# A change to a kernel

A Trainium2 kernel in raw Bass. Each change is traced through the code before it is run; then its result is given, and at the end why.

## The inputs

From the reference program:

~~~python
kernel_name = 'mk_gnn_resnorm_d4_gnn_r64_3a9c32'
~~~

The reference program's inputs, by name, type and shape:

~~~text
x: float32 [100000, 32]
src: int32 [25000]
dst: int32 [25000]
edge_type_86: int32 [25000]
edge_weight: float32 [25000]
L1_gnn_w: float32 [4, 32, 32]
L1_gnn_fc_w: float32 [1, 64]
L1_gnn_fc_b: float32 [1]
L1_gnn_bias: float32 [32]
L2_gnn_weight: float32 [16, 32, 32]
L2_gnn_w_comp: float32 [86, 16]
L2_gnn_self_loop_weight: float32 [32, 32]
L2_gnn_A1_w: float32 [32, 32]
L2_gnn_A1_b: float32 [32]
L2_gnn_A2_w: float32 [32, 32]
L2_gnn_A2_b: float32 [32]
L2_gnn_rel_emb: float32 [86, 32]
~~~

## The kernel

This version passes the check below. Parts that the changes do not touch are left out, as marked.

~~~python
from contextlib import ExitStack, contextmanager
import concourse.bass as bass
from concourse import mybir
ALU = mybir.AluOpType
ACT = mybir.ActivationFunctionType
AX = mybir.AxisListType
F32 = mybir.dt.float32
F16 = mybir.dt.float16
BF16 = mybir.dt.bfloat16
I32 = mybir.dt.int32
P = 128
BIG = 1.0e30
EPS = 1e-5
class Steps:
    def __init__(self, eng, sem, trips=None):
        self.eng, self.sem, self.n, self.off, self.trips, self.dyn = eng, sem, 0, None, trips, 0
    def plus(self, a, b):
        return b if a is None else a + b
    def do(self, ins):
        ins.then_inc(self.sem, 1)
        self.n += 1
    def wait(self, behind=0):
        v = self.off
        if self.dyn:
            v = self.plus(v, self.trips * self.dyn)
        self.eng.wait_ge(self.sem, self.plus(v, self.n - behind))
    def seq(self, ins):
        self.do(ins)
        self.wait()
# ... lines 30 to 47 left out
def gnn_resnorm(nc, x, src, dst, etype, eweight, w1, fc_w, fc_b, bias1, w2, w_comp, w_self, A1w, A1b, A2w, A2b,
                rel_emb, out):
    N, D = x.shape
    E = src.shape[0]
    T = -(-E // P)
    EP = P * T
    LASTV = E - (P - 1) * T
# ... lines 55 to 57 left out
    NB_COL = 256
    NA_CH = -(-(N + 1) // (NB_COL * P))
    HB_COL = 784
    HH = HB_COL // 2
    HA_CH = -(-(N + 1) // (HB_COL * P))
# ... lines 63 to 78 left out
    OOB = 2 * N
    NODE_P = 125
    NROWS = N // NODE_P
    CH = 20
    CR = NROWS // CH
    GT = 4
    NG = T // GT
    assert K_STEPS - 4 == ROUNDS - 1 and T % (2 * U) == 0 and T % GT == 0 and D == 32 and NROWS % CH == 0 and NG % 2 == 1
    ctx = ExitStack()
    with ctx:
        sb = lambda name, shape, dt=F32: ctx.enter_context(nc.sbuf_tensor(name, shape, dt))
        sem = lambda name: ctx.enter_context(nc.semaphore(name))
# ... lines 91 to 105 left out
        XS = sb("XS", [P, T * D])
        XD, YW, SW = sb("XD", [P, T * D]), sb("YW", [P, CW * D]), sb("SW", [P, CW * D])
        Y, S = YW[:, 0:T * D], SW[:, 0:T * D]
# ... lines 109 to 111 left out
        XS3, XD3, Y3, S3 = v3(XS[:, :]), v3(XD[:, :]), v3(Y[:, :]), v3(S[:, :])
        SRD, SRS = RB[:, 0:CW * D], YW[:, 0:CW * D]
        SA = YW[:, 0:CW * D]
# ... lines 115 to 122 left out
        srci, dsti, etyi = e_i("srci"), e_i("dsti"), e_i("etyi")
        ew = e_f("ew")
        srcf, dstf = e_f("srcf"), e_f("dstf")
        rows0 = sb("rows0", [P, LW], I32)
        tmpi, moved = rows0[:, 0:T], dsti
# ... lines 128 to 130 left out
        xsi, xdi = e_i("xsi"), e_i("xdi")
        act0 = e_f("act0")
        osi, odi = xsi, etyi
# ... lines 134 to 153 left out
        AW = NA_CH * P
# ... lines 155 to 164 left out
        ohaT, rhi, rlo = [half(AW), half(AW)], [half(NB_COL), half(NB_COL)], [half(NB_COL), half(NB_COL)]
# ... lines 166 to 221 left out
        ety16 = sb("ety16", [P, T], F16)
# ... lines 223 to 238 left out
        car = sb("car", [P, D])
        tl = sb("tl", [P, D])
        RC = 2 * U
        sq_s = RB[:, 0:2 * RC * D]
        roots = sb("roots", [P, 2 * RC])
        u_all = sb("u_all", [P, 2 * NH * D])
        spare = SW[:, 4 * T:4 * T + 4 * CR * D]
        assert 4 * T + 4 * CR * D <= CW * D
        nxs = (sb("nx", [P, CR * D])[:, :], YW[:, at + GT * P:at + GT * P + CR * D])
        assert at + GT * P + CR * D <= CW * D
        node_x = [spare[:, b * CR * D:(b + 1) * CR * D] for b in range(4)]
        node_buf = lambda h, k: spare[0:NODE_P, bass.ds(h * (2 * CR * D) + k * (CR * D), CR * D)]
        node_sq = (Y[0:NODE_P, 0:CR * D], nxs[1][0:NODE_P, :])
        node_row = [bank[6 + b][0:NODE_P, 0:CR] for b in range(2)]
        dupay, drow = nxs[0][:, 0:CW * 4], nxs[0][:, CW * 4:CW * 4 + LW].bitcast(I32)
        si = drow
        assert CW * 4 + LW <= CR * D
        sq_p = prods[:, :, :].rearrange("p a b -> p (a b)")
        wide_prods = (sq_p, nxs[0][:, 0:1024])
# ... lines 258 to 264 stand in the diff
        s_ztab = sem("zero_rows_written")
        s_const = sem("pool_constants_ready")
        s_ids = sem("indices_digits_masks_ready")
        s_slot = sem("ring_slot_ready")
        s_land = [sem(f"landed{h}") for h in range(2)]
        s_xs, s_ns, s_xd = sem("x_src_landed"), sem("degrees_landed"), sem("x_dst_landed")
        s_rank = sem("rank_steps")
        s_tick = [sem(f"tick_{e}") for e in ("pool", "act", "dve", "pe", "sp")]
        s_oh, s_ohi = sem("low_onehots_ready"), sem("high_onehots_ready")
        s_hfar = sem("high_distances_ready")
        s_ohu = sem("onehots_used")
        s_hist = sem("histogram_done")
        s_tot = sem("totals_ready")
        s_base = sem("bases_ready")
        s_nt = sem("node_table_ready")
        s_ntw = sem("node_table_written")
        s_dve = sem("dve_steps")
        s_ohT = sem("onehots_transposed")
        s_ohTc = sem("transposed_copied")
# ... lines 284 to 301 left out
        s_nout = sem("node_chunk_written")
# ... lines 303 to 308 left out
        s_srt = [[sem(f"sorted_{side}_moved{h}") for h in range(2)] for side in ("dst", "src")]
        s_sget = [[sem(f"sorted_{side}_landed{h}") for h in range(2)] for side in ("dst", "src")]
# ... lines 311 to 338 left out
        s_held, s_heldw = sem("held_row_ready"), sem("held_row_written")
        s_sqw, s_sqr, s_rtw, s_rtr = sem("square_wanted"), sem("square_ready"), sem("root_of_half_wanted"), sem("root_of_half_ready")
        s_full = sem("sums_by_edge_ready")
        s_fullw = sem("sums_by_edge_written")
        s_expz = sem("zeros_ready")
        s_expzw = sem("zeros_written")
        s_exp = sem("list_values_scattered")
        s_expl = sem("list_values_loaded")
        s_stg = [None, sem("group_staged")]
        s_xtp = [None, sem("group_transposed")]
        s_xtc = [None, sem("transposed_group_copied")]
        s_xy, s_xyu = sem("relation_terms_ready"), sem("relation_terms_used")
        s_self = sem("self_loop_terms_copied")
        s_ret = sem("types_transposed")
        s_rab = sem("type_distances_ready")
        s_roh = sem("type_onehots_ready")
        s_rmm = sem("relation_rows_ready")
        s_rcp = sem("relation_rows_copied")
# ... lines 357 to 363 stand in the diff
        edges = lambda a: a[0:(P - 1) * T].rearrange("(p t) -> p t", t=T)
# ... lines 365 to 370 stand in the diff
            return LAND * (ROUNDS * n + i + 1)
        def list_slot_count(a, b, n):
            return b * 2 + 1 + n_times(n, a, 2)
        def n_times(n, a, per):
            return 0 if isinstance(a, int) and a == 0 else n * a * per
        def list_dma(pool, v, n, a, b, w, table, scatter=False):
            with pool.Fori(0, n) as i:
                for h in range(2):
                    pool.wait_ge(s_lslot[v], i * 2 + (list_slot_count(a, b, n) + h))
                    pool.sem_inc(s_tick[0], 1)
                    for j in range(CU):
                        off = bass.IndirectOffsetOnAxis(ap=cidx[:, h, j:j + 1], axis=0)
                        row = cring[:, h, j * w:(j + 1) * w]
                        if scatter:
                            pool.indirect_dma_start(out=table, out_offset=off, in_=row, in_offset=None,
                                                    bounds_check=EP - 1, oob_is_err=False).then_inc(s_lland[v][h], 16)
                        else:
                            pool.indirect_dma_start(out=row, out_offset=None, in_=table,
# ... lines 389 to 404 left out
        def gather_edges(pool, table, idx, dest, w, landed, columns=range(T)):
            for t in columns:
                pool.indirect_dma_start(out=dest[:, t * w:(t + 1) * w], out_offset=None, in_=table,
                                        in_offset=bass.IndirectOffsetOnAxis(ap=idx[:, t:t + 1], axis=0)
                                        ).then_inc(landed, 16)
        RG, CREDIT = RC // GT, 2
        MSG0 = CREDIT * GT
        def done(g):
            return g + (CREDIT + 1)
        def free(g, j):
            return g + (CREDIT if j == 0 else CREDIT - 1)
        def groups(eng, body, round_end=None):
            with eng.Fori(0, ROUNDS - 1) as i:
                for j in range(RG):
                    body(i * RG + j, j, False)
                if round_end:
                    round_end(i)
            for j in range(RG):
                body((ROUNDS - 1) * RG + j, j, j == RG - 1)
        def cols(tile, i, h, w=1):
            return tile[:, bass.ds(i * (2 * U * w) + h * U * w, U * w)]
# ... lines 426 to 434 stand in the diff
                sp.dma_start(wcat[32 * j:32 * j + 32, :].rearrange("i (h o) -> i h o", h=NH),
                             w1.rearrange("h i o -> i h o")).then_inc(s_w, 16)
                with nc.allow_non_contiguous_dma(reason="transposed 32 x 32 weights"):
                    sp.dma_start(aw[32 * j:32 * j + 32, 0:D], A1w.rearrange("o i -> i o")).then_inc(s_w, 16)
                    sp.dma_start(aw[32 * j:32 * j + 32, D:2 * D], A2w.rearrange("o i -> i o")).then_inc(s_w, 16)
                sp.dma_start(aw[32 * j:32 * j + 32, 2 * D:3 * D], w_self).then_inc(s_w, 16)
            sp.dma_start(wsd[:, :], fc_w[0, :].partition_broadcast(P)).then_inc(s_w, 16)
            sp.dma_start(b_bias[:, :], bias1.partition_broadcast(P)).then_inc(s_w, 16)
            sp.dma_start(b_b1[:, :], A1b.partition_broadcast(P)).then_inc(s_w, 16)
            sp.dma_start(b_b2[:, :], A2b.partition_broadcast(P)).then_inc(s_w, 16)
            sp.dma_start(b_fcb[:, :], fc_b.partition_broadcast(P)).then_inc(s_w, 16)
            for j in range(4):
                sp.dma_start(wf[32 * j:32 * j + 32, :].rearrange("i (b o) -> i b o", b=NB),
                             w2.rearrange("b i o -> i b o")).then_inc(s_bd, 16)
            sp.wait_ge(s_zr, 1)
            for tab in (agg_d, att_d, rgcn_d, full_d, *list_d, x1_d):
                sp.dma_start(tab[ZROW:ZROW + 1, :], zrow[0:1, 0:tab.shape[1]]).then_inc(s_ztab, 16)
            sp.dma_start(pay_d[ZROW:ZROW + 1, :], zrow4[:, :]).then_inc(s_ztab, 16)
# ... lines 453 to 471 left out
            def node_store(c, b=0):
                sp.wait_ge(s_nok, c + 1)
                sp.sem_inc(s_tick[4], 1)
                sp.dma_start(node_rows(out, c), node_x[b][0:NODE_P, :]).then_inc(s_nout, 16)
            def node_stored(c):
                sp.wait_ge(s_nout, c * 16 + 16)
                sp.sem_inc(s_tick[4], 1)
            def node_next(c, b, n=CH):
# ... lines 480 to 488 left out
            with sp.Fori(0, CH // 4 - 1) as m:
                for b in range(4):
                    node_next(m * 4 + b, b)
            for b in range(4):
                node_next(CH - 4 + b, b, None)
            def fetch_moves(n, idx, dest, moved_s, landed_s, k=0, ahead_of_last=None):
# ... lines 495 to 497 left out
                def rows(h, at_, landed):
# ... lines 499 to 503 left out
                with sp.Fori(1, n) as i:
                    for h in range(2):
                        rows(h, i * width + (h * CU * D - width), (n * (16 * CU) + i * (16 * CU)) if k else i * (16 * CU))
# ... lines 507 to 509 left out
                for h in range(2):
                    rows(h, n * width + (h * CU * D - width), n * (16 * CU * (k + 1)))
            def put_moves(n, idx, rows, w, staged_s, put_s):
                def stage(h, i):
                    sp.dma_start(aidx[:, h, 0:CU], idx[:, bass.ds(i * (2 * CU) + h * CU, CU)]).then_inc(staged_s[h], 16)
                    sp.dma_start(ring[:, h, 0:CU * w], rows[:, bass.ds(i * (2 * CU * w) + h * (CU * w), CU * w)]
# ... lines 516 to 591 left out
        def _(pool):
            pool.memset(ident[:, :], 0.0).then_inc(s_const, 1)
            pool.memset(ones[:, :], 1.0).then_inc(s_const, 1)
            pool.memset(up[:, :], 1.0).then_inc(s_const, 1)
            pool.memset(low[:, :], 1.0).then_inc(s_const, 1)
            pool.iota(iota_h[:, :], pattern=[[1, NA_CH * P]], base=0, channel_multiplier=0,
                      allow_small_or_imprecise_dtypes=True).then_inc(s_const, 1)
            pool.wait_ge(s_const, 5)
            pool.affine_select(out=ident[:, :], in_=ident[:, :], compare_op=ALU.not_equal, fill=1.0, base=0,
                               pattern=[[-1, P]], channel_multiplier=1).then_inc(s_const, 1)
            pool.affine_select(out=up[:, :], in_=up[:, :], compare_op=ALU.is_gt, fill=0.0, base=0,
                               pattern=[[1, P]], channel_multiplier=-1).then_inc(s_const, 1)
            pool.affine_select(out=low[:, :], in_=low[:, :], compare_op=ALU.is_gt, fill=0.0, base=0,
                               pattern=[[-1, P]], channel_multiplier=1).then_inc(s_const, 1)
            pool.iota(iota_w, pattern=[[1, HB_COL]], base=0, channel_multiplier=0,
                      allow_small_or_imprecise_dtypes=True).then_inc(s_const, 1)
            pool.iota(ramp_c[:, :], pattern=[[-1, LW]], base=CW, channel_multiplier=0,
                      allow_small_or_imprecise_dtypes=True).then_inc(s_const, 1)
            pool.iota(pb[:, 0:1], pattern=[[1, 1]], base=0, channel_multiplier=CW,
                      allow_small_or_imprecise_dtypes=True).then_inc(s_const, 1)
            pool.iota(pneg[:, :], pattern=[[1, 1]], base=0, channel_multiplier=-1,
                      allow_small_or_imprecise_dtypes=True).then_inc(s_const, 1)
# ... lines 614 to 622 stand in the diff
            pool.wait_ge(s_trips[0], 1)
            n0 = pool.value_load(trips_i[0][0:1, 0:1], min_val=1, max_val=CW // (2 * CU))
            pool.wait_ge(s_fullw, 16)
            list_dma(pool, 0, n0, 0, 0, TW, full_d[:, :])
            gather_edges(pool, x[:, :], xdi, XD, D, s_xd, range(XD_EARLY, XD_MID))
            pool.wait_ge(s_payw, 16)
            pool.wait_ge(s_trips[1], 1)
            n1 = pool.value_load(trips_i[1][0:1, 0:1], min_val=1, max_val=CW // (2 * CU))
            list_dma(pool, 1, n1, 0, 0, 4, pay_d[:, :])
            gather_edges(pool, x[:, :], xdi, XD, D, s_xd, range(XD_MID, T))
            pool.wait_ge(s_ltabw[0], n0 * 16)
            pool.sem_inc(s_tick[0], 1)
            def fetch_rows(n, table, moved_s, landed_s, k=0):
                with pool.Fori(0, n) as i:
                    for h in range(2):
                        pool.wait_ge(moved_s[h], (n * 32 + (i * 32 + 16)) if k else (i * 32 + 16))
                        pool.sem_inc(s_tick[0], 1)
                        for j in range(CU):
# ... lines 641 to 656 left out
            def put_trips(idx, rows, w, table, staged_s, put_s, last):
                part = lambda i, h, n: slice((2 * i + h) * n, (2 * i + h + 1) * n) if isinstance(i, int) else (
                    bass.ds(i * (2 * n) + h * n, n))
                def trip(i, first=False):
                    for h in range(2):
# ... lines 662 to 665 left out
                        pool.tensor_copy(out=ring[:, h, 0:CU * w], in_=rows[:, part(i, h, CU * w)]).then_inc(staged_s, 1)
# ... lines 667 to 739 left out
            def out_src_slot(n, b):
                pool.wait_ge(s_oslot, n + 1)
                pool.sem_inc(s_tick[0], 1)
                for t in range(U):
                    pool.indirect_dma_start(out=out[:, :], out_offset=bass.IndirectOffsetOnAxis(
                        ap=oidx[:, b, t:t + 1], axis=0), in_=oring[b][:, t * D:(t + 1) * D], in_offset=None,
                        bounds_check=N - 1, oob_is_err=False).then_inc(s_oland[b], 16)
            pool.wait_ge(s_nout, 16 * CH)
# ... lines 748 to 752 left out
            dma_pass(pool, PASS_OUT_DST, D, out[:, :], scatter=True, limit=N - 1)
            pool.wait_ge(s_held, 1)
            pool.indirect_dma_start(out=out[:, :], out_offset=bass.IndirectOffsetOnAxis(ap=cidx[:, 0, 0:1], axis=0),
                                    in_=y4[:, 0, :], in_offset=None, bounds_check=N - 1, oob_is_err=False
# ... lines 757 to 767 left out
        def _(dve):
# ... lines 769 to 771 left out
            st.do(V.memset(srci[:, :], N))
            st.do(V.memset(dsti[:, :], N))
            st.do(V.memset(etyi[:, :], 0))
            st.do(V.memset(ew[:, :], 0.0))
            st.do(V.memset(relf[:, :], 0.0))
            st.wait()
            dve.sem_inc(s_pad, 1)
            st.do(V.memset(zrow[:, :], 0.0))
            st.do(V.memset(zrow4[:, :], 0.0))
            st.do(V.memset(RB[:, 0:CW * D], 0.0))
            st.do(V.memset(nxs[0][:, 0:CW * 4], -1.0))
            st.wait()
            st.do(V.memset(zrow[:, D:D + 1], float(ZROW)))
            st.do(V.memset(zrow4[:, 0:1], float(ZROW)))
            st.do(V.memset(zrow4[:, 2:3], -1.0))
            st.do(V.memset(zrow4[:, 3:4], float(OOB)))
            for k, none in enumerate((ZROW, 0, -1, -1)):
                st.do(V.memset(none4[:, k:k + 1], float(none)))
            st.wait()
            dve.sem_inc(s_zr, 1)
            dve.sem_inc(s_expz, 1)
            st.do(V.memset(roots[:, :], 1.0))
            st.do(V.memset(bd1[:, :], 0.0))
            st.do(V.memset(bdy[:, :], 0.0))
            st.do(V.memset(bdm[:, :], 0.0))
            for kind, (_, eps) in ROOTS.items():
# ... lines 798 to 808 stand in the diff
            def digits(key, a, b):
                st.seq(V.tensor_scalar(a[:, :], key[:, :], 0.5, 1.0 / HB_COL, ALU.add, ALU.mult))
                st.seq(V.tensor_scalar(a[:, :], a[:, :], -0.5, MAGIC, ALU.add, ALU.add))
                st.seq(V.tensor_scalar(a[:, :], a[:, :], -MAGIC, -1.0, ALU.add, ALU.mult))
                st.seq(V.scalar_tensor_tensor(out=b[:, :], in0=a[:, :], scalar=float(HB_COL), in1=key[:, :], op0=ALU.mult,
                                              op1=ALU.add))
            digits(dstf, a_d, b_d)
            digits(srcf, a_s, b_s)
            dve.sem_inc(s_ids, 1)
            dve.wait_ge(s_const, 13)
            st.do(V.tensor_copy(ident_h[:, :], ident[:, :]))
            st.do(V.memset(emask[:, 0:3 * P], 1.0))
            st.do(V.tensor_copy(emask[:, 3 * P:4 * P], low[:, :]))
            st.wait()
            dve.sem_inc(s_ids, 1)
            with dve.Fori(0, NG) as i:
                for j in range(4):
                    col = lambda t: t[:, bass.ds(i * 4 + j, 1)]
# ... lines 827 to 849 left out
            dve.wait_ge(s_base, 1)
            st.do(V.tensor_copy(base[:, :, :], bank[4][:, 0:2 * HA_CH].rearrange("p (k c) -> p k c", k=2)))
            st.do(V.tensor_copy(tot[:, :, :], bank[5][:, 0:2 * HA_CH].rearrange("p (k c) -> p k c", k=2)))
            st.wait()
            for c in range(1, HA_CH):
                for e in range(c):
                    st.seq(V.tensor_tensor(base[:, :, c:c + 1], base[:, :, c:c + 1], tot[:, :, e:e + 1], ALU.add))
            for k in range(2):
                for c in range(HA_CH):
                    st.do(V.tensor_scalar(hc(IC, k, c), hc(IC, k, c), base[:, k, c:c + 1], float(-1 - ZROW), ALU.add,
                                          ALU.add))
            st.wait()
            dve.wait_ge(s_expzw, 16 * ZERO_DMAS)
            nt = NTB.rearrange("p (n f) -> p n f", f=4)
            for k in range(2):
                h, e = HC[:, k * TB:(k + 1) * TB], IC[:, k * TB:(k + 1) * TB]
                st.do(V.tensor_copy(nt[:, :, 2 * k + 1], h))
                st.seq(V.scalar_tensor_tensor(out=e, in0=h, scalar=0.0, in1=e, op0=ALU.is_gt, op1=ALU.mult))
# ... lines 868 to 873 stand in the diff
            st.seq(V.tensor_scalar(bm[:, :], bm[:, :], -1.0 / D, None, ALU.mult))
            st.seq(V.tensor_scalar(bc[:, :], b_bias[:, :], bm[:, 0:1], None, ALU.add))
            def root():
                dve.sem_inc(s_ri, 1)
                st.n += 1
                st.wait()
                dve.sem_inc(tick, 1)
            wide = lambda t: t.unsqueeze(2).to_broadcast([NODE_P, CR, D])
            def node_pair(m, h):
                x3 = [v3(node_buf(h, k)) for k in range(2)]
                q3 = [v3(node_sq[k]) for k in range(2)]
                row = node_row
                def squares_seen(k, phase):
                    dve.wait_ge(s_sqr, m * 8 + h * 4 + (2 * phase + k + 1))
                    dve.sem_inc(tick, 1)
                def roots_seen(k, phase):
                    dve.wait_ge(s_rtr, m * 8 + h * 4 + (2 * phase + k + 1))
                    dve.sem_inc(tick, 1)
# ... lines 892 to 899 left out
                    squares_seen(k, 0)
                    st.seq(V.tensor_reduce(row[k], q3[k], AX.X, ALU.add))
                    dve.sem_inc(s_rtw, 1)
                for k in range(2):
                    roots_seen(k, 0)
                    st.seq(V.reciprocal(row[k], row[k]))
                    st.seq(V.tensor_tensor(x3[k], x3[k], wide(row[k]), ALU.mult))
                    st.seq(V.tensor_tensor(x3[k], x3[k], mid(bc[0:NODE_P, :], CR), ALU.add))
                    dve.sem_inc(s_sqw, 1)
                for k in range(2):
                    squares_seen(k, 1)
                    st.seq(V.tensor_reduce(row[k], q3[k], AX.X, ALU.add))
                    dve.sem_inc(s_rtw, 1)
                for k in range(2):
                    roots_seen(k, 1)
                    st.seq(V.reciprocal(row[k], row[k]))
                    st.seq(V.tensor_tensor(x3[k], x3[k], wide(row[k]), ALU.mult))
                    dve.sem_inc(s_nok, 1)
# ... lines 918 to 926 stand in the diff
            def rank_onehots(i, b):
                for j in range(4):
                    rk.do(V.tensor_scalar(ohas[b][:, j, :], iota_h[:, :], batch_cols(akey, i, 1, j), None, ALU.is_equal))
                    rk.do(V.tensor_scalar(ohbs[b][:, j, :], iota_h[:, 0:NB_COL], batch_cols(blow, i, 1, j), None,
                                          ALU.is_equal))
                rk.do(V.tensor_scalar(kcol[:, b, :], batch_cols(rkey, i), 0.0, None, ALU.add))
                rk.wait()
                dve.sem_inc(s_oh, 1)
            def rank_batch(i, b):
                rank_onehots(i + 1, 1 - b)
                dve.wait_ge(s_kt, i + 1)
                dve.sem_inc(tick, 1)
                at_ = 0
                for j in range(4):
                    n = (j + 1) * P
                    rk.do(V.scalar_tensor_tensor(out=junk[:, at_:at_ + n], in0=bank[4 + 3 * b][:, 0:n],
                                                 scalar=batch_cols(rkey, i, 1, j), in1=emask[:, 4 * P - n:4 * P],
                                                 op0=ALU.is_equal, op1=ALU.mult, accum_out=rk4[:, j:j + 1]))
# ... lines 945 to 949 left out
                for k in range(2):
                    pair = lambda t: t[1 - b][:, 2 * k:2 * k + 2, :].rearrange("p c n -> p (c n)")
                    rk.do(V.tensor_tensor(pair(rlo), bank[k][:, :], pair(rhi), ALU.subtract))
# ... lines 953 to 1031 left out
                    st.seq(V.tensor_scalar(bit, old[:, 0:T], b, 1, ALU.logical_shift_right, ALU.bitwise_and))
                    if b == 0:
                        st.do(V.tensor_copy(moved[:, :], bit))
                    else:
                        st.do(V.scalar_tensor_tensor(out=moved[:, :], in0=bit, scalar=float(n), in1=moved[:, :],
                                                     op0=ALU.mult, op1=ALU.add))
                    st.do(V.copy_predicated(p3[:, 0:T - n, :], bit[:, n:T].unsqueeze(2).to_broadcast([P, T - n, w]),
                                            p3[:, n:T, :]))
                    st.seq(V.scalar_tensor_tensor(out=new[:, 0:T], in0=bit, scalar=0.0, in1=old[:, 0:T], op0=ALU.is_equal,
                                                  op1=ALU.mult))
                    st.seq(V.copy_predicated(new[:, 0:T - n], bit[:, n:T], old[:, n:T]))
                return far[0], v
            def expand(t3_, bits=range(7, -1, -1)):
                back = lambda ap: ap[:, ::-1, :]
                for b in bits:
                    n, w = 1 << b, t3_.shape[2]
                    bitp = pmask.bitcast(I32)
                    st.seq(V.tensor_scalar(bitp[:, n:T], moved[:, n:T], b, 1, ALU.logical_shift_right, ALU.bitwise_and))
                    st.seq(V.copy_predicated(back(t3_[:, n:T, :]), back(bitp[:, n:T].unsqueeze(2).to_broadcast(
# ... lines 1051 to 1057 stand in the diff
            st.do(V.memset(drow, OOB))
            st.do(V.tensor_copy(d4[:, 0:T, 0], NS3[:, :, 0]))
            st.do(V.tensor_scalar(d4[:, 0:T, 1], srcf[:, :], 1.0, None, ALU.add))
            st.do(V.tensor_copy(d4[:, 0:T, 3], NS3[:, :, 2]))
            st.do(V.tensor_tensor(t3[:, :], NS3[:, :, 2], NS3[:, :, 3], ALU.subtract))
            st.do(V.tensor_scalar(t1[:, :], NS3[:, :, 3], 1.0, None, ALU.is_gt))
            st.do(V.tensor_scalar(t2[:, :], srcf[:, :], float(N), None, ALU.is_lt))
            st.wait()
            st.do(V.tensor_scalar(d4[:, 0:T, 2], t3[:, :], 1.0, None, ALU.add))
            st.seq(V.tensor_tensor(t1[:, :], t1[:, :], t2[:, :], ALU.mult))
            st.seq(V.tensor_reduce(tl[:, 0:1], t1[:, :], AX.X, ALU.add))
            column_max(car[:, 0:1])
            st.seq(V.tensor_reduce(car[:, 1:2], bank[4][:, 0:P], AX.X, ALU.add))
            for v, unit in ((2, 3), (3, 10)):
                st.seq(V.tensor_scalar(trips_i[v][:, :], car[:, v - 2:v - 1], float((1 << unit) - 1), None, ALU.add))
                st.seq(V.tensor_scalar(trips_i[v][:, :], trips_i[v][:, :], unit, None, ALU.logical_shift_right))
                st.seq(V.tensor_scalar(trips_i[v][:, :], trips_i[v][:, :], 2, None, ALU.max))
                if v == 2:
                    st.seq(V.tensor_scalar(trips_i[4][:, :], trips_i[v][:, :], STEP_PUTS + 2, None, ALU.max))
                dve.sem_inc(s_trips[v], 1)
            nd, ns = (dve.value_load(trips_i[v][0:1, 0:1], min_val=1, max_val=CW // (2 * CU)) for v in (2, 3))
            rk, sg = Steps(dve, s_rank, nd), Steps(dve, s_sort, ns)
            st.seq(V.tensor_scalar(wcol[:, :], trips_i[3][:, :], float(2 * CU), None, ALU.mult))
            st.do(V.reciprocal(winv[:, :], wcol[:, :]))
            st.do(V.tensor_scalar(wgap[:, :], wcol[:, :], -1.0, float(CW), ALU.mult, ALU.add))
            far, valid = shift(t1[:, :], d4[:, 0:T, :])
            st.seq(V.tensor_tensor(t3[:, :], far[:, 0:T], ramp_c[:, 0:T], ALU.subtract))
            st.do(V.tensor_scalar(t3[:, :], t3[:, :], pb[:, 1:2], None, ALU.add))
            st.seq(V.tensor_tensor(rkey[:, 0:T], d4[:, 0:T, 1], valid, ALU.mult))
            st.do(V.tensor_scalar(rkey[:, 0:T], rkey[:, 0:T], -1.0, None, ALU.add))
            st.do(V.tensor_scalar(d4[:, 0:T, 1], d4[:, 0:T, 1], -1.0, None, ALU.add))
            st.wait()
            st.seq(V.tensor_copy(lact.bitcast(I32), rkey))
# ... lines 1091 to 1096 stand in the diff
            rank_onehots(0, 0)
            with rk.trip_loop(2 * RANK_STEPS) as i:
                for b in range(2):
                    rank_batch(i * 2 + b, b)
            rk.wait()
            dve.wait_ge(s_kt, rk.trips * 2 + 1)
            dve.wait_ge(s_ohTc, rk.trips * 2 + 1)
            dve.sem_inc(tick, 1)
            pos, row = lkey[:, 0:CW], lval[:, 0:CW]
            st.seq(V.tensor_tensor(pos, rpos[:, 0:CW], d4[:, :, 2], ALU.add))
            st.do(V.tensor_tensor(posf[:, :], pos[:, 0:T], d4[:, 0:T, 3], ALU.is_equal))
            st.seq(V.tensor_scalar(row, pos, 0.5, winv[:, 0:1], ALU.add, ALU.mult))
            st.seq(V.tensor_scalar(row, row, -0.5, MAGIC, ALU.add, ALU.add))
            st.seq(V.tensor_scalar(row, row, -MAGIC, wgap[:, 0:1], ALU.add, ALU.mult))
            st.seq(V.tensor_tensor(row, row, pos, ALU.add))
            st.seq(V.scalar_tensor_tensor(out=row[:, 0:T], in0=row[:, 0:T], scalar=float(-OOB), in1=valid, op0=ALU.add,
                                          op1=ALU.mult))
            st.do(V.tensor_scalar(drow[:, 0:T], row[:, 0:T], float(OOB), None, ALU.add))
# ... lines 1115 to 1233 left out
            nsquare, nroot = [2 * CH], [2 * CH]
# ... lines 1235 to 1402 left out
            st.do(V.tensor_scalar(t2[:, :], srcf[:, :], float(N), None, ALU.is_lt))
            st.wait()
            st.seq(V.tensor_tensor(act0[:, :], t1[:, :], t2[:, :], ALU.mult))
            cs = Steps(dve, s_lst[0], list_trips(0, act0, T))
            p0 = PAY[0][:, :].rearrange("p (j w) -> p j w", w=4)
            st.do(V.tensor_copy(p0[:, T:CW, :], mid(none4[:, :], CW - T)))
            st.do(V.memset(PAY[1][:, :], -1.0))
            st.do(V.tensor_scalar(p0[:, 0:T, 0], ginf[:, :], float(-ZROW), None, ALU.add))
            st.do(V.tensor_copy(p0[:, 0:T, 1], c1[:, :]))
            st.do(V.tensor_scalar(p0[:, 0:T, 2], dstf[:, :], 1.0, None, ALU.add))
            st.do(V.tensor_scalar(p0[:, 0:T, 3], NS3[:, :, 3], 2.0, None, ALU.is_lt))
            st.wait()
            shift_list(act0[:, :], PAY[0], none4[:, :])
            segments(dstf, dmask, dfirst, dcar, dbak, neg=dneg, n=nrow[0])
            nrow[0] += 1
            segment_ends(dmask, dcar, dend)
            st.seq(V.tensor_scalar(t2[:, :], NS3[:, :, 1], 0.0, None, ALU.is_equal))
            st.seq(V.tensor_tensor(t1w[:, 0:T], posf[:, :], t2[:, :], ALU.mult))
            def out_rows(key, flag, dest):
                st.seq(V.scalar_tensor_tensor(out=t2[:, :], in0=key[:, :], scalar=float(-OOB), in1=flag[:, :],
                                              op0=ALU.add, op1=ALU.mult))
                st.seq(V.tensor_scalar(dest[:, :], t2[:, :], float(OOB), None, ALU.add))
            out_rows(srcf, t1w[:, 0:T], osi)
            dve.wait_ge(s_xs, 16 * T)
            st.seq(V.tensor_tensor(Y3, XS3, bc3(c2[:, :], D), ALU.mult))
            segment_sums(Y3, S3, D, dmask, dfirst)
            st.do(V.memset(tm[:, :], 1.0))
            st.wait()
            positions(cs, act0, T, dmask, dfirst, tm[:, 0:1])
            st.do(V.tensor_copy(FULL[:, :, 0:D], S3))
            st.do(V.tensor_copy(FULL[:, :, D], lcnt[:, 0:T]))
            st.do(V.memset(FULL[:, :, D + 1:TW], 0.0))
            st.wait()
            dve.sem_inc(s_full, 1)
            list_masks(0)
            st.do(V.memset(lidx2, ZROW))
            st.wait()
            by4 = lambda ap: ap.rearrange("p (m c) -> p m c", c=CU)
            st.do(V.memset(l0x[:, :], ZROW))
            st.do(V.memset(rows0[:, CW:LW], ZROW))
            st.do(V.tensor_copy(lidx2[:, 0:CW], p0[:, :, 0]))
            st.do(V.tensor_copy(rows0[:, 0:CW], p0[:, :, 0]))
            st.wait()
            st.do(V.tensor_copy(l0x4[:, 0:CW // CU, 0, :], by4(lq[:, 0:CW])))
            st.do(V.tensor_scalar(lnext[:, 0:CW], p0[:, :, 3], 0.0, float(OOB), ALU.is_lt, ALU.mult))
# ... lines 1448 to 1526 left out
            def first_parts(i):
# ... lines 1528 to 1531 left out
                st.seq(V.tensor_tensor(e, chunk(XS, i), over(c2), ALU.mult))
                st.seq(V.tensor_tensor(rb, rb, e, ALU.add))
            def unlisted_center(i):
# ... lines 1535 to 1537 left out
                st.seq(V.tensor_reduce(mean, chunk(XS, i), AX.X, ALU.add))
                st.seq(V.scalar_tensor_tensor(out=v3(xn), in0=bc3(mean, D), scalar=-1.0 / D, in1=chunk(XS, i),
                                              op0=ALU.mult, op1=ALU.add))
                dve.sem_inc(s_sqw, 1)
            def unlisted_scale(i):
                half, inv = roots[:, 0:RC], bank[2][:, 256:256 + RC]
                dve.wait_ge(s_sqr, 2 * CH + i + 1)
                st.seq(V.tensor_reduce(half, v3(pairs[0][:, 0:RC * D]), AX.X, ALU.add))
                dve.sem_inc(s_rtw, 1)
                dve.wait_ge(s_rtr, 2 * CH + i + 1)
# ... lines 1548 to 1620 left out
            st.seq(V.scalar_tensor_tensor(out=XS[:, :], in0=XS[:, :], scalar=1 + ALPHA, in1=Y, op0=ALU.mult, op1=ALU.add))
            dve.sem_inc(s_agu, 1)
            norm_run(XS, sq_n, none, none)
            def logits(rows, k, z):
# ... lines 1625 to 1630 left out
                with sg.trip_loop(2) as i:
                    x8 = rows[:, bass.ds(i * (2 * CU * D), 2 * CU * D)].rearrange("p (t d) -> p t d", d=D)
# ... lines 1633 to 1691 left out
            def add_first(scale):
                with sg.trip_loop(2) as i:
                    e = sq_p[:, 0:2 * CU * D].rearrange("p (t d) -> p t d", d=D)
                    rows = SA[:, bass.ds(i * (2 * CU * D), 2 * CU * D)].rearrange("p (t d) -> p t d", d=D)
# ... lines 1696 to 1698 left out
                    sg.seq(V.tensor_tensor(rows, rows, e, ALU.add))
# ... lines 1700 to 1704 left out
            def parts16(i):
                hi, lo = (chunk16(i)[:, :, k, :] for k in range(2))
                st.seq(V.tensor_scalar(hi, chunk(XS, i), 0.0, None, ALU.add))
                st.seq(V.tensor_tensor(lo, chunk(XS, i), hi, ALU.subtract))
            def add_bias(t, rows):
                def ops(i):
                    st.seq(V.tensor_tensor(chunk(t, i), chunk(t, i), chunk(rows, i), ALU.add))
# ... lines 1712 to 1735 left out
            norm_run(XS, sq_2, add_bias(XS, Y), parts16, both=True)
# ... lines 1737 to 1809 left out
            HALO = (1 << NEAR) - 1
            near_bit = [bank[1][:, b * 64:b * 64 + HALO + RC].bitcast(I32) for b in range(NEAR)]
            window = RB[:, 2 * RC * D:2 * RC * D + (HALO + RC) * D].rearrange("p (t d) -> p t d", d=D)
            def expand_window(i):
                first = isinstance(i, int)
                lead = HALO if first else 0
                rows = Y[:, 0:RC * D] if first else Y[:, bass.ds(i * (RC * D) - HALO * D, (RC + HALO) * D)]
                st.seq(V.tensor_copy(window[:, lead:, :], rows.rearrange("p (t d) -> p t d", d=D)))
# ... lines 1818 to 1830 left out
            def out_fill(rows, idx):
                def fill(i, h):
                    V.tensor_scalar(slot(h), cols(rows, i, h, D), 0.0, None, ALU.add)
                    return V.tensor_scalar(ridx[:, h, :], cols(idx, i, h), 0.0, None, ALU.add)
                return fill
            def out_dst(i):
                part = prods[:, :, :].rearrange("p a b -> p (a b)")[:, 0:RC * D].rearrange("p (t d) -> p t d", d=D)
                over = lambda t: cols2(t, i).unsqueeze(2).to_broadcast([P, RC, D])
                sums, xs, xd = (chunk(t, i) for t in (S, XS, XD))
# ... lines 1840 to 1842 left out
                norm_chunk((XS,), i, sq_area=sq_s)
                st.seq(V.tensor_tensor(y, xs, over(ew), ALU.mult))
# ... lines 1845 to 1866 left out
                st.seq(V.reciprocal(roots[:, 0:1], roots[:, 0:1]))
                st.seq(V.tensor_scalar(row, row, roots[:, 0:1], None, ALU.mult))
                dve.sem_inc(s_held, 1)
            stepped_ring_pass(PASS_OUT_DST, out_fill(XD, odi), lambda i, h: None, 0, extra=65, before_fill=out_dst,
                              filled_work=held_row)
        @block.scalar
        def _(act):
            A = nc.scalar
            tick = s_tick[1]
            n_roots = 0
            def take_roots(kinds, count, after=None):
                nonlocal n_roots
                with act.Fori(0, count) as k:
                    for m, kind in enumerate(kinds):
                        act.wait_ge(s_ri, k * len(kinds) + (n_roots + m + 1))
                        act.sem_inc(tick, 1)
                        A.activation(roots[:, :], roots[:, :], ACT.Sqrt, scale=ROOTS[kind][0] / D,
                                     bias=eps_t[kind][:, 0:1]).then_inc(s_dve, 1)
# ... lines 1885 to 1892 stand in the diff
                for j in range(4):
                    for k, t in enumerate((a_d, a_s)):
                        last = A.activation(hi_far[:, j, k * P:(k + 1) * P], iota_h[:, 0:P], ACT.Abs,
                                            bias=t[:, bass.ds(i * 4 + j, 1)])
                last.then_inc(s_hfar, 1)
                if later:
                    act.wait_ge(s_ohu, i * 4)
                act.wait_ge(s_hfar, i + 1)
                act.sem_inc(tick, 1)
                A.activation(oh_hi[b].rearrange("p j n -> p (j n)"), hi_far.rearrange("p j n -> p (j n)"), ACT.Relu,
                             scale=-1.0, bias=1.0).then_inc(s_ohi, 1)
            high_digits(0, 0, False)
            high_digits(1, 1)
            with act.Fori(1, NG // 2) as k:
                for b in range(2):
                    high_digits(k * 2 + b, b)
            high_digits(NG - 1, 0)
            with act.Fori(0, CH // 4) as m:
# ... lines 1911 to 1921 left out
            nsquare, nroot = [2 * CH], [2 * CH]
# ... lines 1923 to 1950 left out
            with act.Fori(0, nd) as k:
                for b in range(2):
# ... lines 1953 to 1955 left out
                    for m in range(2):
                        last = A.activation(rhi[1 - b][:, 2 * m:2 * m + 2, :].rearrange("p c n -> p (c n)"),
# ... lines 1958 to 1972 left out
            for i in range(ROUNDS):
                half = roots[:, 0:RC]
                act.wait_ge(s_sqw, 2 * CH + i + 1)
                A.activation(pairs[0][:, 0:RC * D], xn, ACT.Square).then_inc(s_sqr, 1)
                act.wait_ge(s_rtw, 2 * CH + i + 1)
# ... lines 1978 to 1996 left out
            norm_acts(XS, sq_n, singles)
# ... lines 1998 to 2037 left out
            norm_acts(XS, sq_2, both=True)
# ... lines 2039 to 2054 left out
                             bank[6 + b][:, 0:256].rearrange("p (t o) -> p t o", t=GT)[:, :, D:2 * D],
                             ACT.Copy).then_inc(s_self, 1)
            def out_src_fill(slot_, b):
                for t in range(U):
                    A.activation(oring[b][:, t * D:(t + 1) * D], XS[:, bass.ds(slot_ * (U * D) + t * D, D)], ACT.Copy,
                                 scale=rr[:, bass.ds(slot_ * U + t, 1)])
                A.activation(oidx[:, b, :], osi[:, bass.ds(slot_ * U, U)], ACT.Copy).then_inc(s_oslot, 1)
            def out_src_round(i):
                for b in range(2):
                    act.wait_ge(s_oland[b], i * (16 * U) + 16 * U)
                    act.sem_inc(tick, 1)
                    out_src_fill(i * 2 + (2 + b), b)
            for b in range(2):
                out_src_fill(b, b)
            groups(act, relation_group, out_src_round)
            act.wait_ge(s_ei, 2)
            A.activation(t1[:, :], t1[:, :], ACT.Tanh).then_inc(s_eo, 1)
            take_roots(("norm",), 3 * ROUNDS + 1)
        @block.tensor
# ... lines 2074 to 2080 stand in the diff
            def count_group(i, b):
                pe.wait_ge(s_ohi, i + 1)
                for j in range(4):
                    pe.wait_ge(s_oh, i * 4 + j + 1)
                    pe.sem_inc(tick, 1)
                    for k in range(2):
                        for h in range(2):
                            last = M.matmul(bank[2 * k + h][:, 0:HH], oh_hi[b][:, j, k * P:(k + 1) * P],
                                            oh_lo[k][:, j, h * HH:(h + 1) * HH], start=False, stop=False)
                    last.then_inc(s_ohu, 1)
            with pe.Fori(0, NG // 2) as m:
                for b in range(2):
                    count_group(m * 2 + b, b)
            count_group(NG - 1, 0)
            for c in range(4):
                last = M.matmul(bank[c][:, 0:HH], ident_h[:, :], zh[:, 0:HH], start=False, stop=True)
            last.then_inc(s_hist, 1)
            pe.wait_ge(s_tot, 1)
# ... lines 2099 to 2119 left out
            def rank_counts(i, b):
# ... lines 2121 to 2130 left out
                for j in range(4):
                    g = bank[5 + j // 2][:, (j % 2) * NB_COL:(j % 2 + 1) * NB_COL]
                    for c in range(NA_CH):
                        for m, part in enumerate((rhi, rlo)):
# ... lines 2135 to 2222 left out
            def relation_row(g):
                pe.wait_ge(s_rcp, g + 1)
                pe.sem_inc(tick, 1)
                for c in range(GT):
                    last = M.transpose(bank[0][:, 0:256].bitcast(F16)[:, c * P:(c + 1) * P],
                                       ety16[:, bass.ds(g * GT + c, 1)].to_broadcast([P, P]), ident_h[:, :])
# ... lines 2229 to 2279 left out
_INS = ['x', 'src', 'dst', 'edge_type_86', 'edge_weight', 'L1_gnn_w', 'L1_gnn_fc_w', 'L1_gnn_fc_b', 'L1_gnn_bias',
# ... lines 2281 to 2300 left out
~~~

## The check

Each version is built for the chip and then run in the instruction-level simulator with its race detector on. The run must end, and the outputs must be finite and agree with the reference within bounds. A version can fail by a data race, a semaphore race, a deadlock, NaN or inf, wrong values, a read of memory that it has not written, or a refusal by the build. The simulator fills memory that was never written with NaN and refuses most reads of bytes that still belong to an earlier tile.

## Change 1, to the kernel above

~~~diff
--- before.py
+++ after.py
@@ -258,7 +258,7 @@
         b1rows, b1ones = dneg[:, :].bitcast(BF16), sneg[:, :].bitcast(BF16)[:, 0:P]
         assert GT * 2 * D == 2 * P
         s_pad = sem("padding_set")
-        s_in = sem("edges_loaded")
+        s_in, s_in2 = sem("edges_loaded"), sem("types_and_weights_loaded")
         s_w = sem("weights_loaded")
         s_bd = sem("basis_weights_loaded")
         s_zr = sem("zero_row_set")
@@ -357,7 +357,7 @@
         s_msg, s_msgu = sem("basis_products_ready"), sem("basis_products_used")
         NODE_STEPS = 2 * (2 + 1 + 3 + 1 + 2)
         ROWS_AHEAD, ROWS_BEHIND = 4, 10
-        XD_EARLY, XD_MID = 136, 180
+        XS_AHEAD, XD_EARLY, XD_MID = 160, 148, 186
         assert CH % 4 == 0 and NG == 7 * ROUNDS == 4 * (SINGLES - 1) + 1 and SINGLES <= 2 * ROUNDS
         single_groups = [range(4 * k, min(4 * k + 4, NG)) for k in range(SINGLES)]
         block = ctx.enter_context(nc.Block())
@@ -365,6 +365,11 @@
         edges_last = lambda a: a[(P - 1) * T:E].rearrange("(p t) -> p t", p=1)
         dense = lambda a, w: a[0:EP, :].rearrange("(p t) d -> p (t d)", t=T)
         PASS_OUT_DST = 0
+        def load_edges(queue, a, tile, loaded):
+            rows = edges(a)
+            queue.dma_start(tile[0:P - 16, :], rows[0:P - 16, :]).then_inc(loaded, 16)
+            queue.dma_start(tile[P - 16:P - 1, :], rows[P - 16:P - 1, :]).then_inc(loaded, 16)
+            queue.dma_start(tile[P - 1:P, 0:LASTV], edges_last(a)).then_inc(loaded, 16)
         def slot_count(n, i, h):
             return 2 * ROUNDS * n + 2 * i + h + 1
         def land_count(n, i):
@@ -426,9 +431,8 @@
         @block.sync
         def _(sp):
             sp.wait_ge(s_pad, 1)
-            for a, t in ((src, srci), (dst, dsti), (etype, etyi), (eweight, ew)):
-                sp.dma_start(t[0:P - 1, :], edges(a)).then_inc(s_in, 16)
-                sp.dma_start(t[P - 1:P, 0:LASTV], edges_last(a)).then_inc(s_in, 16)
+            load_edges(sp, src, srci, s_in)
+            load_edges(sp, etype, etyi, s_in2)
             sp.dma_start(relf[0:NR, 0:NB], w_comp).then_inc(s_w, 16)
             sp.dma_start(relf[0:NR, NB:RW], rel_emb).then_inc(s_w, 16)
             for j in range(4):
@@ -614,9 +618,11 @@
             pool.iota(pb[:, 1:2], pattern=[[1, 1]], base=CW, channel_multiplier=T,
                       allow_small_or_imprecise_dtypes=True).then_inc(s_const, 1)
             pool.wait_ge(s_ids, 1)
-            gather_edges(pool, x[:, :], xsi, XS, D, s_xs)
+            gather_edges(pool, x[:, :], xsi, XS, D, s_xs, range(0, XS_AHEAD))
             pool.wait_ge(s_ntw, 16 * HA_CH)
             gather_edges(pool, nt_d[:, :], srci, S, 4, s_ns)
+            gather_edges(pool, x[:, :], xsi, XS, D, s_xs, range(XS_AHEAD, T))
+            pool.wait_ge(s_ids, 2)
             gather_edges(pool, x[:, :], xdi, XD, D, s_xd, range(0, XD_EARLY))
             pool.wait_ge(s_ztab, 16 * 8)
             pool.wait_ge(s_expzw, 16 * ZERO_DMAS)
@@ -798,11 +804,11 @@
                 st.do(V.memset(eps_t[kind][:, :], eps))
             st.do(V.memset(zh[:, :], 0.0))
             st.wait()
-            dve.wait_ge(s_in, 16 * 8)
+            dve.wait_ge(s_in, 16 * 6)
+            st.seq(V.tensor_scalar(xsi[:, :], srci[:, :], float(N - 1), None, ALU.min))
+            dve.sem_inc(s_ids, 1)
             st.do(V.tensor_scalar(srcf[:, :], srci[:, :], 0.0, None, ALU.add))
             st.do(V.tensor_scalar(dstf[:, :], dsti[:, :], 0.0, None, ALU.add))
-            st.do(V.tensor_scalar(ety16[:, :], etyi[:, :], 0.0, None, ALU.add))
-            st.do(V.tensor_scalar(xsi[:, :], srci[:, :], float(N - 1), None, ALU.min))
             st.do(V.tensor_scalar(xdi[:, :], dsti[:, :], float(N - 1), None, ALU.min))
             st.wait()
             dve.sem_inc(s_ids, 1)
@@ -868,6 +874,8 @@
                 st.do(V.tensor_scalar(nt[:, :, 2 * k], e, float(ZROW), None, ALU.add))
             st.wait()
             dve.sem_inc(s_nt, 1)
+            dve.wait_ge(s_in2, 16 * 6)
+            st.do(V.tensor_scalar(ety16[:, :], etyi[:, :], 0.0, None, ALU.add))
             dve.wait_ge(s_w, 16 * (4 * 4 + 7))
             dve.wait_ge(s_bd, 16 * 4)
             st.seq(V.tensor_reduce(bm[:, :], b_bias[:, :], AX.X, ALU.add))
@@ -918,9 +926,6 @@
             with st.loop(CH // 4, 2 * NODE_STEPS) as m:
                 with st.loop(2, NODE_STEPS) as h:
                     node_pair(m, h)
-            dve.wait_ge(s_nout, 16 * CH)
-            st.do(V.memset(rhi[0], 0.0))
-            st.do(V.memset(rlo[0], 0.0))
             RANK_STEPS = 8 + 1 + 8 + 2 + 1
             def batch_cols(t, i, n=4, j=0):
                 return t[:, bass.ds(i * 4 + j, n)]
@@ -1051,7 +1056,6 @@
                         [P, T - n, w])), back(t3_[:, 0:T - n, :])))
             d4 = dupay.rearrange("p (j w) -> p j w", w=4)
             dve.wait_ge(s_ns, 16 * T)
-            dve.wait_ge(s_nout, 16 * CH)
             st.do(V.memset(rpos, 0.0))
             st.do(V.memset(rkey[:, T:LW], -1.0))
             st.do(V.memset(dupay[:, T * 4:CW * 4], 0.0))
@@ -1091,6 +1095,10 @@
             for part, op, n in ((akey, ALU.logical_shift_right, NB_COL.bit_length() - 1), (blow, ALU.bitwise_and, NB_COL - 1)):
                 st.seq(V.tensor_scalar(lval.bitcast(I32), lact.bitcast(I32), n, None, op))
                 st.seq(V.tensor_copy(part, lval.bitcast(I32)))
+            dve.wait_ge(s_nout, 16 * CH)
+            st.do(V.memset(rhi[0], 0.0))
+            st.do(V.memset(rlo[0], 0.0))
+            st.wait()
             dve.sem_inc(s_rc, 1)
             dve.sem_inc(s_eq, 1)
             dve.sem_inc(s_gu, 1)
@@ -1885,8 +1893,11 @@
                     if after:
                         after(k)
                 n_roots += count * len(kinds)
+            act.wait_ge(s_pad, 1)
+            load_edges(act, dst, dsti, s_in)
+            load_edges(act, eweight, ew, s_in2)
             act.wait_ge(s_const, 13)
-            act.wait_ge(s_ids, 2)
+            act.wait_ge(s_ids, 3)
             def high_digits(i, b, later=True):
                 if later:
                     act.wait_ge(s_ohi, i + 0)
@@ -2074,7 +2085,7 @@
         def _(pe):
             M = nc.tensor
             tick = s_tick[3]
-            pe.wait_ge(s_ids, 3)
+            pe.wait_ge(s_ids, 4)
             for c in range(4):
                 last = M.matmul(bank[c][:, 0:HH], ident_h[:, :], zh[:, 0:HH], start=True, stop=False)
             last.then_inc(s_ohu, 4)
~~~

### Trace

1. The hunks in order.
 - `s_in` splits into `s_in` and `s_in2`.
 - `XD_EARLY` goes from 136 to 148, `XD_MID` from 180 to 186, and `XS_AHEAD` = 160 is new.
 - `load_edges` is new: three DMAs for each array.
 - SP loads src (`s_in`) and etype (`s_in2`).
 - Pool gathers XS in two parts around the S gather, then waits for `s_ids` 2.
 - DVE waits for `s_in` 96, writes `xsi` first, and gives `s_ids` one more increment.
 - `ety16` moves behind `s_nt`, under `s_in2` 96.
 - The `s_nout` wait and the memsets of `rhi[0]`, `rlo[0]` leave the end of the node loop; the second `s_nout` wait (before `rpos`) goes; one wait with both memsets returns before `s_rc`.
 - ACT loads dst (`s_in`) and eweight (`s_in2`), then waits for `s_ids` 3.
 - PE waits for `s_ids` 4.

2. Shapes. `NG == 7 * ROUNDS` with NG = T/4 and ROUNDS = T/(2U) gives 2U = 28. The assert `NG == 4 * (SINGLES - 1) + 1`, odd NG and seven-bit-plus shifts fit T = 196, ROUNDS = 7, NG = 49, SINGLES = 13 ≤ 14. The column ranges then are 0..160 and 160..196 for XS, and 0..148, 148..186, 186..196 for XD. Each covers every column once, so `s_xs` and `s_xd` still total 16*T.

3. `load_edges`: partitions 0..111, 112..126 and 127 are disjoint and complete. `edges(a)` has 127 rows, so `rows[112:127]` is in bounds. DVE's pad memsets finish before `dve.sem_inc(s_pad, 1)`. SP waits for `s_pad`, and ACT now does too, before its first DMA. The padding and the loads are therefore ordered. SP and ACT may both issue plain DMAs by hardware descriptor generation.

4. `s_in` counts: src gives 3 and dst gives 3, so 6 × 16 = 96, exactly DVE's wait. `s_in2` likewise receives etype 3 and eweight 3, 96. Could the two queues satisfy the wait early? Both totals are the full sum of everything that ever increments the semaphore. The Trainium skill's DMA page says that only the full count means the data has landed, and that partial counts from several transfers can mislead. No partial wait is printed here.

5. `s_ids`: 1 after `xsi`, 2 after `srcf`, `dstf`, `xdi`, 3 after the digits, 4 after `ident_h` and `emask`. Previously these were 1, 2, 3.
 - Pool's first wait (1) needs only `xsi`; `st.seq` waits for completion before the increment.
 - Pool's XD gather reads `xdi`, now under wait 2.
 - Pool's gather by `srci` has `s_ids` 1 behind DVE's wait on `s_in`, so the landed indices are ordered for it.
 - ACT's 3 is the digits, which supply the bias `a_d`, `a_s`.
 - PE's 4 is `ident_h`.
 All increments come from DVE, in sequence. No stale number remains in the printed lines.

6. Does any reader meet `ety16`, `etyi` or `ew` before `s_in2`? The digits and rank keys use `srcf`, `dstf`. `relation_row` is far down the PE's stream, behind rank work released by DVE's `s_rc`, itself later than the new `ety16` write. The write is followed by `st.seq(V.tensor_reduce(bm...` which waits for all steps. `odi` shares `etyi`, and its printed use is in the final pass. `ew` appears in `out_dst`, later on the DVE. Lines 827 to 849 are left out.

7. Is `xsi` overwritten while XS gathers are open? `out_rows(srcf, ..., osi)` writes the same bytes as `xsi`. The DVE's `wait_ge(s_xs, 16 * T)` stands after that printed call. Pool's last 36 XS gathers now come later. What orders them before that write? On the Pool queue they precede the XD gathers and the list passes. The call to `out_rows` comes after the rank work; an explicit `s_xs` wait before it is not printed.

8. Taking step 7 further: indirect DMA instructions read their index tile when descriptors are made or while in flight. Pool's XS columns 160..195 come after `s_ntw` and the 196 S gathers. Of these, DVE's `s_ns` wait covers only the S gathers, not the 36 that follow. The rank phase then runs, and the sorts use Pool DMAs (`fetch_rows`, `put_trips`), issued after these gathers in program order. Issue order alone does not prove that the index read has ended. The old code had the XS gathers before the S gathers, but `s_ns` was a different semaphore, so perhaps the old order was also formally only issue order for XS completion. The software descriptors are built by Pool from the index, and a later Pool signal seen by DVE, if it is the full count of a later gather on that queue, orders the index read. The sort of the edges must return through such Pool signals (`s_srt`, `s_sget`, scattered lists) before `out_rows`. Their lines are largely left out. A race is possible only if none intervenes.

9. The moved memsets. Could they wipe live rank data? In the old code the zeros in `rhi[0]`, `rlo[0]` had to survive everything up to `rank_onehots`. So nothing written in between (`rkey`, `d4`, `akey`, `blow`, `wcol`) may share these bytes. Data written earlier would have been lost already. PE and ACT rank work is released by `s_rc`, `s_eq`, `s_gu`, which follow the new `st.wait()`. The order is closed.

10. Which writes lost their protection by `s_nout`? SP's last stores read `node_x`, that is `spare = SW[:, 4*T:...]`, SW from column 784. DVE now may write `rpos`, `rkey`, `dupay`, `drow`, `t1`, `t2`, `t3`, `car`, `akey`, `blow`, `lval` while those stores fly. `dupay` and `drow` lie in `nxs[0]`, its own tensor "nx", not read by those stores; `node_sq` uses Y and `nxs[1]`. `NS3` is only read. `t1`, `car`, `tl` are separate by name. The homes of `rpos`, `rkey`, `akey`, `blow`, `lval` and the shift scratch are in lines left out; nothing printed puts them in `spare`.

11. Could the later wait hang? SP's stores need only `s_nok`, which DVE has given in the node loop, and the target 16*CH = 320 is their full sum. Pool's own `s_nout` wait before scattering `out` stays.

12. `st` counting: removing two `do` calls outside `st.loop` and adding two later with `st.wait()` keeps `n` equal to the increments. The ACT increments on `s_dve` occur only inside `root()`, with nothing pending.

13. XD columns 148..185 and 136..147 are fetched sooner. Would another use of XD's tail collide? `XD` is its own tensor; its printed writes begin after the gathers. The aliases in left-out lines cannot be judged.

14. Weighing: counts, waits and coverage agree everywhere printed. The riskiest access is DVE's work on rank scratch beside SP's open stores from `spare`. The line closing the printed part is `dupay, drow = nxs[0]...`, with the new `s_nout` wait before `rhi[0]`. The forecast is a pass, with a data race as the alternative.

Verdict before the run: it passes the check (chance of passing: 76 in 100).

### Result

The version failed with a data race.

~~~text
RaceCondition: Single-core race (core 0)
WRITE(xsi) without proper synchronization with prior op READ(xsi) that updates x_src_landed to 2576, but this WRITE only waited on x_src_landed >= 2560.
Prior Instruction I-1830 :  PL DMACopy out=[dt.float32@XS_set+5120:[[6272, 128], [1, 32]]] in=[dt.float32@in_x_dram_set:[[32, 100000], [1, 32]], dt.int32@xsi_set+160:[[196, 128], [1, 1]], R[Pool_last_index_1828]] queue=qPoolDynamic mode=Copy oob_is_err=True cce_op=AluOpType.bypass single_packet=False ant_dge_precooked=False  update:S[x_src_landed]+=16
Current Instruction I-5050 : DVE TensorScalarPtr wait:S[dve_steps]>=447 out=[dt.int32@xsi_set:[[196, 128], [1, 196]]] in=[dt.float32@t2_set:[[200, 128], [1, 196]], 200000] op0=AluOpType.add reverse0=False op1=AluOpType.bypass reverse1=False apply_transpose=False is_tensor_scalar_addr=False is_scalar_tensor_tensor=False is_tensor_tensor_scan=False negate_second_output=False  update:S[dve_steps]++1
~~~

## Trying a fix

Steps 7 and 8 found it. The read's count 2576 = 16 * 161 is column 160, first of the 36 gathers behind `s_ns`; the write, `out_rows` into `osi`, is covered to 2560 = 16 * 160. The existing full wait on `s_xs` must precede that call.

~~~diff
--- before.py
+++ after.py
@@ -1431,6 +1431,6 @@
                                               op0=ALU.add, op1=ALU.mult))
                 st.seq(V.tensor_scalar(dest[:, :], t2[:, :], float(OOB), None, ALU.add))
+            dve.wait_ge(s_xs, 16 * T)
             out_rows(srcf, t1w[:, 0:T], osi)
-            dve.wait_ge(s_xs, 16 * T)
             st.seq(V.tensor_tensor(Y3, XS3, bc3(c2[:, :], D), ALU.mult))
             segment_sums(Y3, S3, D, dmask, dfirst)
~~~

The wait for `16 * T` = 3136 covers every gather that reads `xsi`, so both the reported write and all 36 late columns are ordered. No count changes. Pool issues these gathers before its list passes and needs nothing that DVE gives after `out_rows`, so a deadlock is not expected. The remaining risk is a second race behind this one, likely around `xdi`, `XD` or scratch whose lines are left out. Chance of passing: 85 in 100.

The patched version passed the check.

The pass confirms that the moved wait closes the reported race and that the build, simulator and outputs accept this version; it was not run on a chip. It cures the fault and keeps all of the change. It gives up only the overlap of unfinished `xsi` gathers with the two operations of `out_rows`; the first of them writes `t2`, so a wait between them would do too. The feared race around `xdi` or `XD` did not appear.

## Why change 1 failed

The rule, which the message applies, is that an overwrite of an index tile must be ordered after the completion of each gather that reads it, or after something that itself follows those reads.

Before the change all 196 `xsi` gathers preceded the `srci` gathers, so DVE's `dve.wait_ge(s_ns, 16 * T)` was likely what covered them. It now follows only the first 160.

Chip harm is unclear. On each DMA engine a gather's increment lands only after every earlier write from that engine, which supports the old order. After the late gathers, Pool's printed stream issues only the first XD gathers before it waits for `s_fullw`. Besides `s_xs` itself, only the `s_xd` signals of those XD gathers could order the write, and no printed DVE line waits for them before `out_rows`.

The trace in hindsight. Step 7 found the exact pair, and step 8 stated the decisive fact: "DVE's `s_ns` wait covers only the S gathers, not the 36 that follow." Step 8 then assumed that sort signals "must return" an order to DVE before `out_rows`, though it admitted that those lines were left out. No printed line established that order for the late gathers. The printed lines speak against it: `fetch_rows` and `put_trips` are defined, and so called, only after Pool's wait for `s_fullw`, and by its name that semaphore follows `s_full`, which DVE gives after `out_rows`.

Step 8 also called the old order "formally only issue order for XS completion". That does not hold: the message credits DVE with `x_src_landed` >= 2560, the 160 gathers issued ahead of the S gathers, although DVE's own `s_xs` wait stands after the write. In the old order the `srci` gathers counted by `s_ns` were issued after all 196 `xsi` gathers, and their full count, which every DMA engine posts only after its earlier writes, gives that more force than issue order.

The printed `dve.wait_ge(s_xs, 16 * T)` directly after the overwriting call, together with `osi` aliasing `xsi`, was enough to keep the suspicion open. Step 14 then dropped it, claimed that waits agree everywhere printed, and named the `spare` stores as the riskiest access. The patched version passed with those stores as they were. The counts in steps 2, 4 and 5 hold. Step 13 names the wrong columns: 136 to 147 and 180 to 185 move to an earlier range, while 148 to 179 stay in the middle one. This has no part in the failure.

To carry over. When gathers are moved behind others on a queue, find each later overwrite of their index tile, including through aliases, and check that a wait before it still covers the last moved gather. A wait on a different semaphore may have covered them only by the old issue order.
